# A change to a kernel

A Trainium2 kernel in Tile. Each change is traced through the code before it is run; then its result is given, and at the end why.

## The inputs

From the reference program:

~~~python
kernel_name = 'mk_gnn_resnorm_d1_gnn_r8_bc10ac'
def setup_inputs(seed: int=0):
    np.random.seed(seed)
    _w = jnp.asarray
    def _rec_inputs():
        import jax
        import jax.numpy as jnp
        _gk = jax.random.key(seed)
        x = -0.0008691 + 1 * jax.random.normal(jax.random.fold_in(_gk, 1), (6250, 128), jnp.float32)
        src = jax.random.randint(jax.random.fold_in(_gk, 2), (100000,), 0, 6250, jnp.int32)
        dst = jax.random.randint(jax.random.fold_in(_gk, 3), (100000,), 0, 6250, jnp.int32)
        _o = jnp.argsort(dst, stable=True)
        src = src[_o]
        dst = dst[_o]
        edge_type_2 = jax.random.randint(jax.random.fold_in(_gk, 12), (100000,), 0, 2, jnp.int32)
        return (x, src, dst, edge_type_2)
    x, src, dst, edge_type_2 = _rec_inputs()
    def _L0_gnn_setup():
        import jax, jax.numpy as jnp
        import numpy as np
        IN_DIM = 128
        OUT_DIM = 128
        N_NODES = 1250
        N_EDGES = 80000
        key = jax.random.key(seed)
        ks = jax.random.split(key, 9)
        X = jax.random.normal(ks[0], (N_NODES, IN_DIM), dtype=jnp.float32)
        edge_index = jax.random.randint(ks[1], (2, N_EDGES), 0, N_NODES, dtype=jnp.int64)
        edge_types = jax.random.randint(ks[2], (N_EDGES,), 0, 2, dtype=jnp.int64)
        s = 1.0 / np.sqrt(IN_DIM)
        W_data = jax.random.uniform(ks[3], (OUT_DIM, IN_DIM), minval=-s, maxval=s, dtype=jnp.float32)
        b_data = jax.random.uniform(ks[4], (OUT_DIM,), minval=-s, maxval=s, dtype=jnp.float32)
        W_control = jax.random.uniform(ks[5], (OUT_DIM, IN_DIM), minval=-s, maxval=s, dtype=jnp.float32)
        b_control = jax.random.uniform(ks[6], (OUT_DIM,), minval=-s, maxval=s, dtype=jnp.float32)
        W_self = jax.random.uniform(ks[7], (OUT_DIM, IN_DIM), minval=-s, maxval=s, dtype=jnp.float32)
        b_self = jax.random.uniform(ks[8], (OUT_DIM,), minval=-s, maxval=s, dtype=jnp.float32)
        return {'X': X, 'edge_index': edge_index, 'edge_types': edge_types, 'W_data': W_data, 'b_data': b_data, 'W_control': W_control, 'b_control': b_control, 'W_self': W_self, 'b_self': b_self}
    _L0_gnn_all = _L0_gnn_setup()
    _L0_gnn_in = {k: v for k, v in _L0_gnn_all.items() if k in ('W_data', 'b_data', 'W_control', 'b_control', 'W_self', 'b_self')}
    del _L0_gnn_all
    return {'x': x, 'src': src, 'dst': dst, 'edge_type_2': edge_type_2, 'L0_gnn_W_data': _L0_gnn_in['W_data'], 'L0_gnn_b_data': _L0_gnn_in['b_data'], 'L0_gnn_W_control': _L0_gnn_in['W_control'], 'L0_gnn_b_control': _L0_gnn_in['b_control'], 'L0_gnn_W_self': _L0_gnn_in['W_self'], 'L0_gnn_b_self': _L0_gnn_in['b_self']}
~~~

## The kernel

This version passes the check below. Parts that the changes do not touch are left out, as marked.

~~~python
from contextlib import ExitStack
from math import prod
import concourse.bass as bass
import concourse.tile as tile
from concourse import mybir
from concourse.bass import ds
from concourse.masks import make_identity
from concourse._compat import with_exitstack
F32 = mybir.dt.float32
BF16 = mybir.dt.bfloat16
I32 = mybir.dt.int32
AF = mybir.ActivationFunctionType
ALU = mybir.AluOpType
AX = mybir.AxisListType
SP = mybir.EngineType.SP
ACT = mybir.EngineType.Activation
PSUM = bass.MemoryType.PSUM
DRAM = bass.MemoryType.DRAM
P = 128
D = 128
D3 = 3 * D
N = 6250
E = 100000
NB = 49
NP = NB * P
EPS = 1e-05
BAD = 1e6
def slots_of(edges):
    return -(-int(edges + 3.9 * edges ** 0.5) // P)
WN = 160
EP = 124
KT = 22
WIN = KT * EP
KS = [0, 6, 12, 17, KT]
GROUPS = [1, 2] + [4] * 9
NW = sum(GROUPS)
R = 32
W4 = WN - P
NT = 2 * NB
NS = 25
LIST = 64
EL = 6
BASE = 128.0
GN = 125
NGB = -(-(N - NW * WN) // GN)
GT = [slots_of(16 * min(GN, N - NW * WN - GN * i)) for i in range(NGB)]
GB = 4
NBD = -(-(NW + NGB) // 16) * 16
RH = 4
RL = E // (125 * RH)
class Buf:
    def __init__(self, plan, pool, shape, dtype, name, bufs=1, room=None):
        self.pool, self.shape, self.dtype, self.name, self.bufs, self.room = (
            pool, shape, dtype, name, bufs, room)
        plan.rings.setdefault(name, []).append(self)
        self.users, self.keys, self.tile = [], {}, None
    @property
    def t(self):
        if self.tile is None:
            if self.room is None:
                self.tile = self.pool.tile(self.shape, self.dtype, name=self.name, bufs=self.bufs)
            else:
                p, *dims = self.shape
                t = self.pool.tile([p, self.room], self.dtype, name=self.name, bufs=self.bufs)
                names = "abcd"[: len(dims)]
                sizes = dict(zip(names, dims))
                self.tile = t[:, : prod(dims)].rearrange(
                    f"p ({' '.join(names)}) -> p {' '.join(names)}", **sizes)
        return self.tile
# ... lines 70 to 72 left out
    def __init__(self, alts, due, lat):
        self.alts, self.due, self.lat, self.slack, self.size = alts, due, lat, 0.0, 0
        self.deps, self.after, self.out = [], [], []
class Plan:
    HOP = {"PE": 0.29, "ACT": 0.16, "DVE": 0.14, "POOL": 0.15, "SP": 0.12}
    OWN = {"DVE": 0.06, "ACT": 0.1}
    OTHER = 0.5
    SLACK = dict.fromkeys(("t_raw", "win", "xc", "t_xc", "xr", "xrg", "xb", "out"), 6.0)
    SLACK.update(gl=3.0, packed_b=2.0)
    FROM = 60.0
    BEGIN, RATE, LAND = 1.2, 0.28, 0.8
    def __init__(self):
        self.ops, self.rings = [], {}
    def add(self, engine, dur, fn, due, r=(), w=(), lat=0.0, size=0):
        alts = engine if isinstance(engine, list) else [(engine, dur, fn)]
        op = Op(alts, due, lat)
        op.index, op.size = len(self.ops), size
        kind = [(i[0] if isinstance(i, tuple) else i).name for i in w] or ["out"]
        if engine == "SP" and due > self.FROM:
            op.slack = self.SLACK.get(kind[0], 0.0)
        self.ops.append(op)
        deps = set()
        for items, writes in ((r, False), (w, True)):
            for item in items:
                b, key = item if isinstance(item, tuple) else (item, None)
                for k, (ws, rs) in b.keys.items():
                    if key is None or k is None or k == key:
                        deps.update(ws)
                        if writes:
                            deps.update(rs)
                if writes and key is None:
                    b.keys = {}
                ws, rs = b.keys.setdefault(key, ([], []))
                if writes:
                    b.keys[key] = ([op], [])
                else:
                    rs.append(op)
                if not b.users or b.users[-1] is not op:
                    b.users.append(op)
        deps.discard(op)
        op.deps = list(deps)
        return op
    def since(self, op, engine):
        return op.ready + (0.0 if op.alts[0][0] == engine else self.OTHER)
# ... lines 117 to 137 left out
        def offer(op):
            for e, _, _ in op.alts:
                lists.setdefault(e, []).append(op)
                free.setdefault(e, 0.0)
# ... lines 142 to 183 left out
        for _, _, _, fn in order:
# ... lines 185 to 199 left out
def split(n, parts):
    return [n // parts + (i < n % parts) for i in range(parts)]
@with_exitstack
def kernel_body(ctx, tc, x, xt, edges, w, bias, out):
    nc = tc.nc
    const = ctx.enter_context(tc.tile_pool(name="const", bufs=1))
    total = const.tile([1, 1], I32, name="total")
    with ExitStack() as main:
        sums_over_windows(main, tc, x, xt, edges, w, bias, out, total)
    matched = nc.values_load(total[0:1, 0:1])
    with tc.If(matched != E), ExitStack() as rest:
        sums_over_all(rest, tc, x, xt, edges, w, bias, out)
def dve(cols, rate=1.04):
    return 0.07 + cols * rate / 1000
def act(cols):
    return 0.055 + cols / 1200
def sums_over_windows(ctx, tc, x, xt, edges, w, bias, out, total):
    nc = tc.nc
    V, A, G, T, S = nc.vector, nc.scalar, nc.gpsimd, nc.tensor, nc.sync
    dram = ctx.enter_context(tc.tile_pool(name="dram", bufs=1, space=DRAM))
    const = ctx.enter_context(tc.tile_pool(name="consts", bufs=1))
    work = ctx.enter_context(tc.tile_pool(name="work", bufs=2))
    ps = ctx.enter_context(tc.tile_pool(name="ps", bufs=1, space=PSUM))
    ctx.enter_context(tc.manual_schedule())
    plan = Plan()
    add = plan.add
    table = dram.tile([NT * P, D3], BF16, name="table")
    packed = dram.tile([len(GROUPS), 2, P, NT], BF16, name="packed")
    past = dram.tile([len(GROUPS), 4, R, 4 * NT], BF16, name="past")
    def B(pool, shape, dtype, name, bufs=1, room=None):
        return Buf(plan, pool, shape, dtype, name, bufs, room)
    def C(shape, dtype, name):
        return Buf(plan, const, shape, dtype, name, 1)
    XC = 4 * WN
    T0 = 36.0
    TW = 13.0
    LAT = 0.0
    G0 = 20
    GC = 1.3
    SPD = 0.45
    RP, RA, RS = 1, 14, 0.9
    GAP, LEAD, LF, SF = -6, 110, .3, .018
    r0 = C([125, RH, 1], I32, "r0")
    add("SP", SPD, lambda: S.dma_start(
        r0.t, edges.rearrange("(p h k) c -> p h (k c)", p=125, h=RH)[:, :, 1:2]), -10.0, w=[r0],
# ... lines 245 to 252 left out
    iota_f = C([P, P], F32, "iota_f")
    add("POOL", 0.4, lambda: G.iota(iota_f.t, pattern=[[1, P]], base=0, channel_multiplier=0,
                                    allow_small_or_imprecise_dtypes=True), 0.0, w=[iota_f])
    pid = C([P, 1], F32, "pid")
    add("POOL", 0.2, lambda: G.iota(pid.t, pattern=[[0, 1]], base=0, channel_multiplier=1,
                                    allow_small_or_imprecise_dtypes=True), 0.0, w=[pid])
    def vec(due, cols, fn, r, w, rate=1.04):
        return add("DVE", dve(cols, rate), fn, due, r, w)
    bound_f = C([P, NBD], F32, "bound_f")
    vec(0.1, NW, lambda: V.tensor_scalar_mul(bound_f.t[:, :NW], iota_f.t[:, :NW], float(WN)),
        [iota_f], [(bound_f, 0)])
    vec(0.1, NBD - NW, lambda: V.tensor_scalar(bound_f.t[:, NW:], iota_f.t[:, : NBD - NW], float(GN),
                                          float(NW * WN), op0=ALU.mult, op1=ALU.add),
        [iota_f], [(bound_f, 1)])
    ones = C([P, 1], F32, "ones")
# ... lines 268 to 284 left out
    vec(3, P, lambda: V.tensor_scalar_add(iota1_b.t[:, :P], iota_f.t, 1.0), [iota_f],
        [(iota1_b, 0)])
    vec(3, W4, lambda: V.tensor_scalar_add(iota1_b.t[:, P:], iota_f.t[:, :W4], 1.0 + P),
        [iota_f], [(iota1_b, 1)])
    slot_f = C([P, R], BF16, "slot_f")
    vec(4, R, lambda: V.tensor_scalar_add(slot_f.t, iota_f.t[:, :R], BASE), [iota_f], [slot_f])
    ltri_f = C([P, P], F32, "ltri_f")
    vec(4, P, lambda: V.tensor_scalar(ltri_f.t, iota_f.t[:, :P], pid.t, None, op0=ALU.is_gt),
        [iota_f, pid], [ltri_f])
    ltri = C([P, P], BF16, "ltri")
    vec(6, P, lambda: V.tensor_copy(ltri.t, ltri_f.t), [ltri_f], [ltri])
    tri = C([P, P], BF16, "tri")
    tri_f = C([P, P], F32, "tri_f")
    tri_d = C([P, P], F32, "tri_d")
    pid2 = C([P, 1], F32, "pid2")
    vec(4, 1, lambda: V.tensor_scalar(pid2.t, pid.t, EP - 0.5, -1000.0, op0=ALU.is_gt,
                                      op1=ALU.mult), [pid], [pid2])
    vec(4, 1, lambda: V.tensor_add(pid2.t, pid2.t, pid.t), [pid2, pid], [pid2])
    vec(4, P, lambda: V.tensor_scalar(tri_f.t, iota_f.t[:, :P], pid2.t, None, op0=ALU.is_gt),
# ... lines 304 to 323 left out
        vec(0.3, P, lambda i=i: V.memset(one3.t[R * i : R * i + 1, :], 1.0), [], [one3], 0.3)
    counts = C([P, len(GROUPS) + NGB], F32, "counts")
# ... lines 326 to 335 left out
    def count_rows():
        for h in range(RH):
            T.matmul(row_ps.t[:NBD, 0:1], begun.t[:, h, :], ones.t[:125], start=h == 0,
                     stop=h == RH - 1)
# ... lines 340 to 371 left out
    def load_edges(b, n, out_, due, buf, key, engine, rows=P):
        def fn():
            eng, typ = {"SP": (S, SP), "ACT": (A, ACT), "POOL": (G, mybir.EngineType.Pool)}[engine]
            if b:
                at = nc.values_load(
                    first.t[0:1, b : b + 1], engines=(typ,), min_val=0, max_val=E - n,
                    skip_runtime_bounds_check_because="it counts edges and is held to E - n")
                src = edges[ds(at, n), :]
            else:
                src = edges[:n, :]
            eng.dma_start(out_(), src.rearrange("(p k) c -> p k c", k=n // rows))
        dur = (2.0 if engine == "POOL" else 1.6) if b else SPD
        add(engine, dur, fn, due, [first] if b else [], [(buf, key)], lat=2.0)
# ... lines 385 to 393 left out
    evict = lambda o, src, cols, due, r, w, lat=0.0: add(
        [("ACT", act(cols), lambda: A.copy(o(), src())),
         ("DVE", dve(cols), lambda: V.tensor_copy(o(), src()))], None, None, due, r, w, lat)
    copy = lambda o, src, cols, due, r, w: add(
        [("ACT", 0.1 + cols / 1000, lambda: A.copy(o(), src())),
         ("DVE", 0.11 + cols * 0.00104, lambda: V.tensor_copy(o(), src()))], None, None, due, r, w)
    acopy = lambda o, src, cols, due, r, w: add(
        "ACT", 0.18 + cols / 1000, lambda: A.copy(o(), src()), due, r, w)
    m3 = C([P, NT, D3], BF16, "m3")
    tv = table.rearrange("(b p) c -> p b c", p=P)
    table_b = Buf(plan, None, None, None, "table_b")
    packed_b = Buf(plan, None, None, None, "packed_b")
    past_b = Buf(plan, None, None, None, "past_b")
    hots_all = C([P, KT * max(GROUPS) * NT], BF16, "hots")
    hots_2 = C([P, KT * 2 * NT], BF16, "hots_2")
    m3_key = lambda g: [(m3, (min(g, NS - 1), i)) for i in range(3)]
    MS = 1.3
    LOP = 2
    XB = [12, 12, 12, 13]
# ... lines 413 to 425 left out
    def load_x(q):
        if q in loads:
            c, i, j, q0 = loads[q]
            add("SP", SPD, lambda: S.dma_start(
                xf(c)[:, i * P : j * P], xt[:, q0 * P : (q0 + j - i) * P]),
                -9.0 + 0.5 * q, [], [(xts[c], i)], size=(j - i) * P * D * 4)
    for q in range(NS):
        load_x(q)
    for q in range(NS):
        bs = range(2 * q, min(2 * q + 2, NB))
        nb = len(bs)
        due = 4.0 + MS * q
# ... lines 438 to 445 left out
        for i, b in enumerate(bs):
            c, k, xk = pieces[b]
            def product(i=i, c=c, k=k, mt=mt, nb=nb):
                if i == 0:
                    T.matmul(mt()[:, : 2 * nb * D].rearrange("p (b f) -> p b f", b=nb), one3.t,
                             brows.t[:, None, : 2 * D].to_broadcast([P, nb, 2 * D]), start=True,
                             stop=False, skip_group_check=True)
                T.matmul(mt()[:, 256 * i : 256 * i + 256], xf(c)[:, k * P : k * P + P],
                         w_sb.t[:, : 2 * D], start=False, stop=False, skip_group_check=True)
            add("PE", 0.45 if i else 0.66, product, due + 0.5 * i, [xk, w_sb, one3, brows], [key])
        pv3 = lambda mt=mt, nb=nb: mt()[:, : 2 * nb * D].rearrange("p (t f) -> p t f", f=D)
        mv3 = lambda i, ts=ts: m3.t[:, ts, i * D : (i + 1) * D]
        def less_part(i, mt=mt, mv3=mv3, nb=nb):
            T.matmul(mt()[:, : 2 * nb * D], minus.t, mv3(i), start=False, stop=True,
                     skip_group_check=True)
# ... lines 461 to 466 left out
            add("DVE", dve(n), lambda pv3=pv3, mv3=mv3: V.tensor_sub(mv3(2), pv3(), mv3(1)),
                due + 2.4, [key, (m3, (q, 1))], [(m3, (q, 2))])
# ... lines 469 to 476 left out
    def own(o, lhs, n):
        qs = [(j, min(R, n - R * j)) for j in range(-(-n // R))]
        for j, m in qs:
            T.matmul(o(j, m), lhs(j, m), w_sb.t[:, 2 * D :], start=False, stop=False,
                     skip_group_check=True)
        for j, m in qs:
            T.matmul(o(j, m), one3.t[:, :m], brows.t[:, 2 * D :], start=False, stop=False,
                     skip_group_check=True)
    def close(tag, n0, step, rows, sums_a, block, due, queues=("SP",)):
        nw = len(sums_a)
        nb = nw + bool(block)
        m0 = rows
        xr = B(work, [P, nb, D], F32, "xr" + tag, 2, (GB + (tag == "")) * D)
        h = xr
        pick = lambda ap: ap[n0 : n0 + nw * step, :].rearrange("(b p) f -> p b f", p=step)[:m0]
        late = m3_key(NS - 1)
        add("SP", SPD, lambda: S.dma_start(xr.t[:m0, :nw, :], pick(x)), due - 20, late,
            [(xr, ("x", k)) for k in range(nw)], size=m0 * nw * D * 4)
        mb = R * len(block)
# ... lines 496 to 506 left out
            def mms():
                o = lambda j, m: f.t[R * j : R * j + R, :D]
                for j, (_, bs) in enumerate(block):
                    T.matmul(o(j, R), fold.t, bs.t, start=True, stop=False, skip_group_check=True)
                own(o, lambda j, m: xb.t[:, j, :], mb)
# ... lines 512 to 570 left out
        for j, (at, _) in enumerate(block):
            e = queues[j % len(queues)]
            add(e, 0.1, lambda at=at, j=j, e=e: (A if e == "ACT" else S).dma_start(
                out[at : at + R, :], h.t[R * j : R * j + R, nw, :]), due2 + 2,
                [(h, ("n", nw))], [], lat=2.0)
    def ranks(gi, w0, nw, when, late, step, engines):
        nh = (nw + 1) // 2
        win = B(work, [EP, nw, KT, 3], I32, "win", 2, 4 * KT * 3)
        for i in range(nw):
            load_edges(w0 + i, WIN, lambda i=i: win.t[:, i, :, :], when - 6 + 0.1 * i, win, i,
# ... lines 581 to 584 left out
        wr = lambda b: b.t.rearrange("p k w -> p w k")
        fl = lambda b: b.t.rearrange("p k w d -> p (k w) d")
        f2 = lambda b: b.t.rearrange("p k w -> p (k w)")[:, :, None].to_broadcast([EP, n, 2])
        tag, ro = ("", rm) if gi else ("0", KT)
        F = lambda name, dt=F32: B(work, [EP, KT, nw], dt, name + tag, 1, ro)
        F2 = lambda name: B(work, [EP, KT, nw, 2], BF16, name + tag, 1, 2 * ro)
        rel, lows, inside, far, u, pay = (F(k) for k in ("rel", "low", "inside", "far", "u", "pay"))
        cb, lo = F("cb", I32), F("lo", I32)
        st1, lo1, to1, slot2 = F2("st1"), F2("lo1"), F2("to1"), F2("slot2")
        vec(when, n, lambda: V.tensor_sub(wr(rel), win.t[:, :, :, 1],
                                          wbase.t[:EP, w0 : w0 + nw, None].to_broadcast(sh)),
# ... lines 596 to 609 left out
        tl = when + late - 2
        vec(tl, n, lambda: V.tensor_single_scalar(wr(lo), win.t[:, :, :, 0], 127,
                                                  op=ALU.bitwise_and), [win], [lo])
        vec(tl, 2 * n, lambda: V.tensor_scalar_add(fl(lo1), f2(lo), 1.0), [lo], [lo1])
        copy(lambda: fl(to1), lambda: f2(rel), 2 * n, tl, [rel], [to1])
        vec(tl, n, lambda: V.tensor_add(far.t, cb.t, far.t), [cb, far], [far])
        vec(tl, n, lambda: V.scalar_tensor_tensor(
            wr(pay), wr(far), 128.0, win.t[:, :, :, 0], op0=ALU.mult, op1=ALU.add),
            [win, far], [pay])
        vec(tl, n, lambda: V.scalar_tensor_tensor(
            pay.t, pay.t, 256.0, rel.t, op0=ALU.mult, op1=ALU.add), [pay, rel], [pay])
        wide = nw * NT
        if gi:
            mine = hots_2 if nw < max(GROUPS) else hots_all
            hots = [mine] * 4
            ha = lambda: mine.t[:, : KT * wide].rearrange("p (k w c) -> p k w c", w=nw, c=NT)
            hv = lambda c: ha()[:, KS[c] : KS[c + 1]]
            spans = [(0, KT, ha)]
# ... lines 628 to 639 left out
        slot = F("slot")
# ... lines 641 to 658 left out
            def before(ci=ci):
                for k in range(KS[ci], min(KS[ci + 1], KT - 1)):
                    j = k % 4
                    T.matmul(cnt.t[R * j : R * j + R, :wide], later.t[:EP, R - 1 - k : 2 * R - 1 - k],
                             flat(k, EP), start=k < 4, stop=k + 4 > KT - 2, skip_group_check=True)
# ... lines 664 to 682 left out
            def rank(k0=k0, k1=k1, acc=acc):
                for k in range(k0, k1):
                    for j in range(4):
                        T.matmul(acc.t[R * j : R * j + R, (k - k0) * wide : (k - k0 + 1) * wide],
                                 tri.t[:, R * j : R * j + R], flat(k, P), start=k == k0, stop=True,
                                 skip_group_check=True)
# ... lines 689 to 695 left out
        base, slots = BASE, slot_f
# ... lines 697 to 717 left out
            def scatter(k0=k0, k1=k1, two=two):
                for k in range(k0, k1):
                    for i in range(nw):
                        q = 64 * (i % 2)
                        T.matmul(vv()[q : q + 64, i // 2, :],
                                 two.t[:EP, (k - k0) * nw + i].rearrange("p f r -> p (f r)"),
                                 one(k)[:EP, i, :], start=k == 0 and i < 2, stop=k == KT - 1,
                                 skip_group_check=True)
# ... lines 726 to 731 left out
        def take():
            if both:
                A.copy(vs.t[:, :both], vv()[:, :both])
            if both < nh:
                A.copy(vs.t[:64, both], vv()[:64, both])
        add("ACT", act(nh * NT), take, d2 + 1, [vt], [vs])
        def put():
            if both:
                S.dma_start(packed[gi, :both].rearrange("h p c -> p h c"), vs.t[:, :both])
            if both < nh:
                S.dma_start(packed[gi, both, :64], vs.t[:64, both])
# ... lines 743 to 753 left out
        pv = B(work, [EP, nw, KT], F32, "pv", 1, rm)
        d3 = d2 + 3
        vec(d3, n, lambda: V.scalar_tensor_tensor(
            pv.t, slot.t.rearrange("p k w -> p w k"), base + R - 0.5,
            pay.t.rearrange("p k w -> p w k"), op0=ALU.is_ge, op1=ALU.mult), [slot, pay], [pv])
        m8 = B(work, [EP, nw, 8], F32, "m8", 1, 32)
        for i in range(nw):
            vec(d3, KT, lambda i=i: V.max(m8.t[:, i, :], pv.t[:, i, :]), [pv], [(m8, i)])
        fl8 = B(work, [EP, nw, 8], F32, "fl8", 1, 32)
        n8 = B(work, [EP, nw], F32, "n8", 1, 4)
        n8b = B(work, [EP, nw], BF16, "n8b", 1, 4)
        vec(d3, 8 * nw, lambda: V.tensor_single_scalar(fl8.t, m8.t, 0.5, op=ALU.is_ge), [m8],
            [fl8])
        vec(d3, 8 * nw, lambda: V.tensor_reduce(n8.t, fl8.t, axis=AX.X, op=ALU.add), [fl8], [n8])
        vec(d3, nw, lambda: V.tensor_copy(n8b.t, n8.t), [n8], [n8b])
        sp_ps = low()
        def prefix():
            for j in range(4):
                T.matmul(sp_ps.t[R * j : R * j + R, 0:nw], ltri.t[:EP, R * j : R * j + R], n8b.t,
                         start=True, stop=True, skip_group_check=True)
        add("PE", 0.05, prefix, d3, [ltri, n8b], [sp_ps])
        pos0 = B(work, [EP, nw], F32, "pos0", 1, 4)
        vec(d3, nw, lambda: V.tensor_copy(pos0.t, sp_ps.t[:EP, 0:nw]), [sp_ps], [pos0])
        pos = B(work, [EP, nw * EL, 2], BF16, "pos", 1, 8 * EL)
        s4 = [EP, nw, EL, 2]
        vec(d3, nw * EL * 2, lambda: V.tensor_tensor(
            pos.t.rearrange("p (w e) d -> p w e d", e=EL),
            iota_f.t[:EP, None, :EL, None].to_broadcast(s4),
            pos0.t[:, :, None, None].to_broadcast(s4), op=ALU.add), [pos0, iota_f], [pos])
        hl = B(work, [EP, nw * EL, LIST], BF16, "hl", 1, 4 * EL * LIST)
        h4 = [EP, nw * EL, LIST // 2, 2]
        vec(d3, nw * EL * LIST, lambda: V.tensor_tensor(
            hl.t.rearrange("p e (c d) -> p e c d", d=2),
            iota_b.t[:EP].rearrange("p (c d) -> p c d", d=2)[:, None].to_broadcast(h4),
            pos.t[:, :, None, :].to_broadcast(h4), op=ALU.is_equal), [pos, iota_b], [hl], 0.52)
        ci_ = B(work, [EP, nw, 8], I32, "ci", 1, 32)
        vec(d3, 8 * nw, lambda: V.tensor_copy(ci_.t, m8.t), [m8], [ci_])
        fi = B(work, [EP, nw, 8, 3], I32, "fi", 1, 96)
        for j, (sft, msk) in enumerate(((8, 127), (15, 127), (0, 255))):
            vec(d3, 8 * nw, lambda j=j, sft=sft, msk=msk: V.tensor_scalar(
                fi.t[:, :, :, j], ci_.t, sft, msk, op0=ALU.arith_shift_right,
                op1=ALU.bitwise_and), [ci_], [(fi, j)])
        f4 = B(work, [EP, nw, 8, 3], BF16, "f4", 1, 96)
        vec(d3, 24 * nw, lambda: V.tensor_copy(f4.t, fi.t), [fi], [f4])
        def listed():
            for i in range(nw):
                q = 64 * (i % 2)
                o = 8 + 4 * (i // 2)
                for e in range(EL):
                    T.matmul(sp_ps.t[q : q + 64, o : o + 3], hl.t[:, i * EL + e, :],
                             f4.t[:, i, e, :], start=e == 0, stop=e == EL - 1,
                             skip_group_check=True)
# ... lines 806 to 822 left out
        for pr in range(nh):
# ... lines 824 to 828 left out
            for i in range(2 * pr, min(2 * pr + 2, nw)):
                q = 64 * (i % 2)
                gl = B(work, [P, D3], BF16, "gl", 8)
                add("SP", SPD, lambda gl=gl, sr=sr, q=q: S.dma_start(gl.t[64:], sr.t[q : q + 64]),
                    d3 + 2 + pr, [sr], [(gl, "s")], lat=2.0)
                gls.append(gl)
        bads = B(work, [EP, 3], F32, "bads", 1)
        bad8 = B(work, [EP, 8], F32, "bad8", 1)
        vec(d3 + 3, n, lambda: V.tensor_reduce(bads.t[:, 0:1], slot.t.rearrange("p k w -> p (k w)"),
                                               axis=AX.X, op=ALU.max), [slot], [(bads, 0)])
        vec(d3 + 3, 1, lambda: V.tensor_single_scalar(bads.t[:, 0:1], bads.t[:, 0:1],
                                                      base + BASE - 1.5, op=ALU.is_ge),
            [(bads, 0)], [(bads, 0)])
        vec(d3 + 3, nw, lambda: V.tensor_scalar(
            bad8.t[:, :nw], m8.t[:, :, EL], 0.5, None, op0=ALU.is_ge, op1=ALU.add,
            accum_out=bads.t[:, 1:2]), [m8], [bad8, (bads, 1)])
        vec(d3 + 3, nw, lambda: V.tensor_add(bad8.t[:, :nw], n8.t, pos0.t), [n8, pos0], [bad8])
        vec(d3 + 3, nw, lambda: V.tensor_scalar(
            bad8.t[:, 4 : 4 + nw], bad8.t[:, :nw], LIST + 0.5, None, op0=ALU.is_ge, op1=ALU.add,
            accum_out=bads.t[:, 2:3]), [bad8], [bad8, (bads, 2)])
        nbad = B(work, [EP, 1], F32, "nbad", 1)
        vec(d3 + 3, 3, lambda: V.tensor_reduce(nbad.t, bads.t, axis=AX.X, op=ALU.add), [bads],
            [nbad])
        vec(d3 + 3, 1, lambda: V.scalar_tensor_tensor(
            counts.t[:EP, gi : gi + 1], nbad.t, -BAD, counts.t[:EP, gi : gi + 1], op0=ALU.mult,
            op1=ALU.add), [nbad, (counts, gi)], [(counts, gi)])
        return to_d, gls
    def sums(gi, w0, nw, placed):
        to_d, gls = placed
        xc = B(work, [D, nw * WN], F32, "xc", 2, XC)
# ... lines 859 to 874 left out
                add("DVE", dve(half * NT, 0.335), lambda sp=sp, rs=rs: V.tensor_scalar(
                    sp.t[:, rs], sp.t[:, rs], pid1.t, None, op0=ALU.is_equal), due - 4 + q,
                    [sp, pid1], [sp])
# ... lines 878 to 892 left out
                def stage1(g=g, gp=gp, sp=sp, last=last):
                    for t in range(2 if last else 4):
                        T.matmul(gp.t[R * t : R * t + R, :D3], sp.t[:, :, 4 * g + t],
                                 m3.t[:, 4 * g + t, :], start=True, stop=True)
# ... lines 897 to 905 left out
                def stage2(g=g, gs=gs, a=a, hot2=hot2, last=last):
                    for j in range(4):
                        T.matmul(a.t[R * j : R * j + R, :D3], hot2.t[:, g, R * j : R * j + R],
                                 gs.t, start=g == 0, stop=False, skip_group_check=True)
                    for c in range(3):
                        T.matmul(a.t[R * c : R * c + R, D3:], hot2.t[:, g, P:],
                                 gs.t[:, c * D : (c + 1) * D], start=False, stop=last,
                                 skip_group_check=True)
                add("PE", 0.18, stage2, d + 0.9, [gs, (hot2, (g >= 9) + (g >= 17))], [a])
                if g == 12:
                    def own_a(i=i, a=a, xc=xc):
                        own(lambda j, m: a.t[R * j : R * j + R, :D],
                            lambda j, m: xc.t[:, i * WN + R * j : i * WN + R * j + R], P)
# ... lines 919 to 926 left out
    def gathered(bis, when, step):
        nt, k_ = GT[bis[0]], len(bis)
        n = nt * k_
        gi = len(GROUPS) + bis[0]
# ... lines 931 to 936 left out
        rel, lows, ins, far = (G2(k) for k in ("rel", "lows", "ins", "far"))
        cb, idx = G2("cb", I32), B(work, [P, n], I32, "t_idx", 2, top)
# ... lines 939 to 956 left out
        vec(d, n, lambda: V.scalar_tensor_tensor(
            idx.t.rearrange("p (b k) -> p b k", k=nt), far.t, 128.0, raw.t[:, :, :, 0],
            op0=ALU.mult, op1=ALU.add), [far, raw], [idx])
        vec(d, 2 * n, lambda: V.tensor_tensor(code.t, f2(rel), f2(ins), op=ALU.mult), [rel, ins],
            [code])
        KB = 6
        got = []
        for j, bi in enumerate(bis):
            n0 = NW * WN + bi * GN
            xc = B(work, [D, P], F32, "t_xc", 2)
            start = when + step * nt * j
# ... lines 968 to 970 left out
            for k in range(nt):
                at = start + step * k
                kk = j * nt + k
                if k % KB == 0:
                    kn = min(KB, nt - k)
                    hot = B(work, [P, kn, P], BF16, "t_hot", 2, KB * P)
                    s4 = [P, kn, P // 2, 2]
                    vec(at + 1, kn * P, lambda hot=hot, kk=kk, kn=kn, s4=s4: V.tensor_tensor(
                        hot.t.rearrange("p k (c d) -> p k c d", d=2),
                        iota1_b.t[:, :P].rearrange("p (c d) -> p c d", d=2)[:, None]
                        .to_broadcast(s4), code.t[:, kk : kk + kn, None, :].to_broadcast(s4),
                        op=ALU.is_equal), [code, (iota1_b, 0)], [hot], 0.52)
                m = B(work, [P, D3], BF16, "t_msg", 2)
                add("POOL", GC, lambda m=m, kk=kk: G.indirect_dma_start(
                    out=m.t, out_offset=None, in_=table[:, :],
                    in_offset=bass.IndirectOffsetOnAxis(ap=idx.t[:, kk : kk + 1], axis=0)),
                    at, [idx, table_b], [m], lat=3.0)
                def mm(m=m, hot=hot, k=k, ga=ga):
                    for i in range(-(-nn // R)):
                        T.matmul(ga.t[R * i : R * i + R, :D3], hot.t[:, k % KB, R * i : R * i + R],
                                 m.t, start=k == 0, stop=False, skip_group_check=True)
# ... lines 992 to 998 left out
    w0 = 0
    todo = []
    for gi, nw in enumerate(GROUPS):
# ... lines 1002 to 1005 left out
        else:
            span = nw * TW
            when = max(when + late + 22 * step + GAP, T0 + w0 * TW - LEAD)
            late, step, engines = LF * span, SF * span, ["SP"]
        todo.append((gi, w0, nw, when, late, step, engines))
        w0 += nw
    placed = [ranks(*a) for a in todo]
    held = []
    for gi, w0, nw, *_ in todo:
        got = sums(gi, w0, nw, placed[gi])
        held += [(i * WN + P, bs) for i, _, _, bs in got]
        block, held = (held, []) if gi else ([], held)
# ... lines 1018 to 1041 left out
def sums_over_all(ctx, tc, x, xt, edges, w, bias, out):
    nc = tc.nc
    dram = ctx.enter_context(tc.tile_pool(name="dram_all", bufs=1, space=DRAM))
    const = ctx.enter_context(tc.tile_pool(name="const_all", bufs=1))
    work = ctx.enter_context(tc.tile_pool(name="work_all", bufs=2))
    ps = ctx.enter_context(tc.tile_pool(name="ps_all", bufs=1, space=PSUM))
    EC = 125
    rows = dram.tile([2 * NP, D], F32, name="rows_all")
    own = dram.tile([NP, D], F32, name="own_all")
    sums = dram.tile([N + P, D], F32, name="sums")
    w_sb = const.tile([D, D3], F32, name="w_all")
    nc.sync.dma_start(w_sb, w)
    b_sb = const.tile([1, D3], F32, name="b_all")
    nc.sync.dma_start(b_sb, bias)
    one = const.tile([1, P], F32, name="one_all")
    nc.vector.memset(one, 1.0)
    for b in range(NB):
        xs = work.tile([D, P], F32, name="xs_all")
        nc.sync.dma_start(xs, xt[:, b * P : (b + 1) * P])
        y = ps.tile([P, D3], F32, name="y_all")
        nc.tensor.matmul(y, xs, w_sb, start=True, stop=False)
        nc.tensor.matmul(y, one, b_sb, start=False, stop=True)
        ys = work.tile([P, D3], F32, name="ys_all")
# ... lines 1065 to 1069 left out
    ident = const.tile([P, P], F32, name="ident_all")
    make_identity(nc, ident)
    earlier = const.tile([P, P], F32, name="earlier")
# ... lines 1073 to 1075 left out
    spare = const.tile([P, 1], F32, name="spare")
    nc.gpsimd.iota(spare, pattern=[[0, 1]], base=N, channel_multiplier=1,
                   allow_small_or_imprecise_dtypes=True)
    zero = const.tile([P, D], F32, name="zero")
# ... lines 1080 to 1083 left out
    with tc.For_i(0, E, EC) as i:
        e = work.tile([EC, 3], I32, name="e")
        nc.sync.dma_start(e, edges[ds(i, EC), :])
        far = work.tile([EC, 1], I32, name="far_all")
        nc.vector.tensor_scalar(far, e[:, 2:3], 0.0, float(NP), op0=ALU.not_equal, op1=ALU.mult)
        idx1 = work.tile([EC, 1], I32, name="idx1")
        nc.vector.tensor_add(idx1, far, e[:, 0:1])
        m = work.tile([EC, D], F32, name="m")
# ... lines 1092 to 1095 left out
        to = work.tile([EC, 1], F32, name="to")
        nc.vector.tensor_copy(to, e[:, 1:2])
        to_ps = ps.tile([EC, EC], F32, name="to_ps")
        nc.tensor.transpose(to_ps, to.to_broadcast([EC, EC]), ident[:EC, :EC])
        same = work.tile([EC, EC], F32, name="same")
        nc.vector.tensor_single_scalar(same, to_ps, to, op=ALU.is_equal)
        again = work.tile([EC, EC], F32, name="again")
        n_again = work.tile([EC, 1], F32, name="n_again")
        nc.vector.scalar_tensor_tensor(again, same, 1.0, earlier[:EC, :EC], op0=ALU.mult,
                                       op1=ALU.mult, accum_out=n_again)
        away = work.tile([EC, 1], F32, name="away")
        nc.vector.tensor_sub(away, spare[:EC], to)
        nc.vector.scalar_tensor_tensor(away, n_again, 0.0, away, op0=ALU.is_gt, op1=ALU.mult)
        dest = work.tile([EC, 1], I32, name="dest")
        nc.vector.tensor_add(dest, away, to)
        sum_ps = ps.tile([EC, D], F32, name="sum_ps")
        nc.tensor.matmul(sum_ps, same, m, start=True, stop=True)
        sm = work.tile([EC, D], F32, name="sm")
# ... lines 1114 to 1118 left out
    for b in range(NB):
# ... lines 1120 to 1122 left out
        for name, src in (("s_in", sums), ("o_in", own), ("x_in", x)):
            t = work.tile([P, D], F32, name=name)
            nc.sync.dma_start(t[:n], src[bs, :])
            parts.append(t)
        h = work.tile([P, D], F32, name="h_all")
        nc.vector.tensor_add(h[:n], parts[0][:n], parts[1][:n])
        nc.vector.scalar_tensor_tensor(h[:n], h[:n], 0.0, parts[2][:n], op0=ALU.max, op1=ALU.add)
        st = work.tile([P, 6], F32, name="st_all")
        nc.vector.bn_stats(st[:n], h[:n])
        mv = work.tile([P, 2], F32, name="mv_all")
        nc.vector.bn_aggr(mv[:n], st[:n])
        v = work.tile([P, 4], F32, name="v_all")
# ... lines 1135 to 1144 left out
def kernel(x, src, dst, edge_type_2, L0_gnn_W_data, L0_gnn_b_data, L0_gnn_W_control,
# ... lines 1146 to 1162 left out
    args = [
        nc.dram_tensor(name, a.shape, mybir.dt.from_np(a.dtype), kind="ExternalInput").ap()
        for name, a in arrays.items()
    ]
    args.append(nc.dram_tensor("out_0", (N, D), F32, kind="ExternalOutput").ap())
# ... lines 1168 to 1172 left out
~~~

## The check

Each version is built for the chip and then run in the instruction-level simulator with its race detector on. The run must end, and the outputs must be finite and agree with the reference within bounds. A version can fail by a data race, a semaphore race, a deadlock, NaN or inf, wrong values, a read of memory that it has not written, or a refusal by the build. The simulator fills memory that was never written with NaN and refuses most reads of bytes that still belong to an earlier tile. Tile gives a tile its slot at its first write; tiles of one tag take their slots in the order in which the code first writes them, while other ready work may be reordered; a deadlock over slots is found when the kernel is built.

## Change 1, to the kernel above

~~~diff
--- before.py
+++ after.py
@@ -211,6 +211,8 @@
         sums_over_all(rest, tc, x, xt, edges, w, bias, out)
 def dve(cols, rate=1.04):
     return 0.07 + cols * rate / 1000
+def pool(cols, rate=1.0):
+    return 0.2 + cols * rate / 1000
 def act(cols):
     return 0.055 + cols / 1200
 def sums_over_windows(ctx, tc, x, xt, edges, w, bias, out, total):
@@ -232,13 +234,14 @@
         return Buf(plan, const, shape, dtype, name, 1)
     XC = 4 * WN
     T0 = 36.0
+    DOUBLE = ('lo1', 'to1', 'pay', 'slot', 'slot2', 'pv')
     TW = 13.0
     LAT = 0.0
     G0 = 20
     GC = 1.3
     SPD = 0.45
     RP, RA, RS = 1, 14, 0.9
-    GAP, LEAD, LF, SF = -6, 110, .3, .018
+    GAP, LEAD, LF, SF = -12, 110, .3, .018
     r0 = C([125, RH, 1], I32, "r0")
     add("SP", SPD, lambda: S.dma_start(
         r0.t, edges.rearrange("(p h k) c -> p h (k c)", p=125, h=RH)[:, :, 1:2]), -10.0, w=[r0],
@@ -258,6 +261,10 @@
                                     allow_small_or_imprecise_dtypes=True), 0.0, w=[pid])
     def vec(due, cols, fn, r, w, rate=1.04):
         return add("DVE", dve(cols, rate), fn, due, r, w)
+    def vp(on_pool, due, cols, fn, r, w, rate=1.04, slow=1.0):
+        if on_pool:
+            return add("POOL", pool(cols, slow), lambda: fn(G), due, r, w)
+        return add("DVE", dve(cols, rate), lambda: fn(V), due, r, w)
     bound_f = C([P, NBD], F32, "bound_f")
     vec(0.1, NW, lambda: V.tensor_scalar_mul(bound_f.t[:, :NW], iota_f.t[:, :NW], float(WN)),
         [iota_f], [(bound_f, 0)])
@@ -397,6 +404,8 @@
     copy = lambda o, src, cols, due, r, w: add(
         [("ACT", 0.1 + cols / 1000, lambda: A.copy(o(), src())),
          ("DVE", 0.11 + cols * 0.00104, lambda: V.tensor_copy(o(), src()))], None, None, due, r, w)
+    pcopy = lambda o, src, cols, due, r, w: add(
+        "POOL", pool(cols), lambda: G.tensor_copy(o(), src()), due, r, w)
     acopy = lambda o, src, cols, due, r, w: add(
         "ACT", 0.18 + cols / 1000, lambda: A.copy(o(), src()), due, r, w)
     m3 = C([P, NT, D3], BF16, "m3")
@@ -404,8 +413,6 @@
     table_b = Buf(plan, None, None, None, "table_b")
     packed_b = Buf(plan, None, None, None, "packed_b")
     past_b = Buf(plan, None, None, None, "past_b")
-    hots_all = C([P, KT * max(GROUPS) * NT], BF16, "hots")
-    hots_2 = C([P, KT * 2 * NT], BF16, "hots_2")
     m3_key = lambda g: [(m3, (min(g, NS - 1), i)) for i in range(3)]
     MS = 1.3
     LOP = 2
@@ -486,7 +493,7 @@
         nw = len(sums_a)
         nb = nw + bool(block)
         m0 = rows
-        xr = B(work, [P, nb, D], F32, "xr" + tag, 2, (GB + (tag == "")) * D)
+        xr = B(work, [P, nb, D], F32, "xr" + tag, 2 if tag == "" else 1, (5 if tag == "" else NGB) * D)
         h = xr
         pick = lambda ap: ap[n0 : n0 + nw * step, :].rearrange("(b p) f -> p b f", p=step)[:m0]
         late = m3_key(NS - 1)
@@ -573,6 +580,30 @@
             add(e, 0.1, lambda at=at, j=j, e=e: (A if e == "ACT" else S).dma_start(
                 out[at : at + R, :], h.t[R * j : R * j + R, nw, :]), due2 + 2,
                 [(h, ("n", nw))], [], lat=2.0)
+    m8 = C([EP, NW, 8], F32, "m8")
+    n8b = C([EP, NW], BF16, "n8b")
+    pos_all = C([EP, NW], F32, "pos_all")
+    smax = C([EP, len(GROUPS)], F32, "smax")
+    def count_bad(due):
+        bads = C([EP, 3], F32, "bads")
+        bad = C([EP, 3 * NW], F32, "bad")
+        ng = len(GROUPS)
+        vec(due, ng, lambda: V.tensor_scalar(
+            bad.t[:, :ng], smax.t, BASE + BASE - 1.5, None, op0=ALU.is_ge, op1=ALU.add,
+            accum_out=bads.t[:, 0:1]), [smax], [(bad, 0), (bads, 0)])
+        vec(due, NW, lambda: V.tensor_scalar(
+            bad.t[:, NW : 2 * NW], m8.t[:, :, EL], 0.5, None, op0=ALU.is_ge, op1=ALU.add,
+            accum_out=bads.t[:, 1:2]), [m8], [(bad, 1), (bads, 1)])
+        vec(due, NW, lambda: V.tensor_add(bad.t[:, 2 * NW :], n8b.t, pos_all.t), [n8b, pos_all],
+            [(bad, 2)])
+        vec(due, NW, lambda: V.tensor_scalar(
+            bad.t[:, 2 * NW :], bad.t[:, 2 * NW :], LIST + 0.5, None, op0=ALU.is_ge, op1=ALU.add,
+            accum_out=bads.t[:, 2:3]), [(bad, 2)], [(bad, 2), (bads, 2)])
+        nbad = C([EP, 1], F32, "nbad")
+        vec(due, 3, lambda: V.tensor_reduce(nbad.t, bads.t, axis=AX.X, op=ALU.add), [bads], [nbad])
+        vec(due, 1, lambda: V.scalar_tensor_tensor(
+            counts.t[:EP, 0:1], nbad.t, -BAD, counts.t[:EP, 0:1], op0=ALU.mult, op1=ALU.add),
+            [nbad, (counts, 0)], [(counts, 0)])
     def ranks(gi, w0, nw, when, late, step, engines):
         nh = (nw + 1) // 2
         win = B(work, [EP, nw, KT, 3], I32, "win", 2, 4 * KT * 3)
@@ -586,8 +617,8 @@
         fl = lambda b: b.t.rearrange("p k w d -> p (k w) d")
         f2 = lambda b: b.t.rearrange("p k w -> p (k w)")[:, :, None].to_broadcast([EP, n, 2])
         tag, ro = ("", rm) if gi else ("0", KT)
-        F = lambda name, dt=F32: B(work, [EP, KT, nw], dt, name + tag, 1, ro)
-        F2 = lambda name: B(work, [EP, KT, nw, 2], BF16, name + tag, 1, 2 * ro)
+        F = lambda name, dt=F32: B(work, [EP, KT, nw], dt, name + tag, 1 + (name in DOUBLE), ro)
+        F2 = lambda name: B(work, [EP, KT, nw, 2], BF16, name + tag, 1 + (name in DOUBLE), 2 * ro)
         rel, lows, inside, far, u, pay = (F(k) for k in ("rel", "low", "inside", "far", "u", "pay"))
         cb, lo = F("cb", I32), F("lo", I32)
         st1, lo1, to1, slot2 = F2("st1"), F2("lo1"), F2("to1"), F2("slot2")
@@ -612,15 +643,13 @@
                                                   op=ALU.bitwise_and), [win], [lo])
         vec(tl, 2 * n, lambda: V.tensor_scalar_add(fl(lo1), f2(lo), 1.0), [lo], [lo1])
         copy(lambda: fl(to1), lambda: f2(rel), 2 * n, tl, [rel], [to1])
-        vec(tl, n, lambda: V.tensor_add(far.t, cb.t, far.t), [cb, far], [far])
         vec(tl, n, lambda: V.scalar_tensor_tensor(
-            wr(pay), wr(far), 128.0, win.t[:, :, :, 0], op0=ALU.mult, op1=ALU.add),
-            [win, far], [pay])
+            pay.t, u.t, 128.0, lo.t, op0=ALU.mult, op1=ALU.add), [u, lo], [pay])
         vec(tl, n, lambda: V.scalar_tensor_tensor(
             pay.t, pay.t, 256.0, rel.t, op0=ALU.mult, op1=ALU.add), [pay, rel], [pay])
         wide = nw * NT
         if gi:
-            mine = hots_2 if nw < max(GROUPS) else hots_all
+            mine = B(work, [P, KT * wide], BF16, "hots", 2, KT * max(GROUPS) * NT)
             hots = [mine] * 4
             ha = lambda: mine.t[:, : KT * wide].rearrange("p (k w c) -> p k w c", w=nw, c=NT)
             hv = lambda c: ha()[:, KS[c] : KS[c + 1]]
@@ -756,30 +785,30 @@
         vec(d3, n, lambda: V.scalar_tensor_tensor(
             pv.t, slot.t.rearrange("p k w -> p w k"), base + R - 0.5,
             pay.t.rearrange("p k w -> p w k"), op0=ALU.is_ge, op1=ALU.mult), [slot, pay], [pv])
-        m8 = B(work, [EP, nw, 8], F32, "m8", 1, 32)
         for i in range(nw):
-            vec(d3, KT, lambda i=i: V.max(m8.t[:, i, :], pv.t[:, i, :]), [pv], [(m8, i)])
+            vec(d3, KT, lambda i=i: V.max(m8.t[:, w0 + i, :], pv.t[:, i, :]), [pv], [(m8, w0 + i)])
+        m8g = lambda: m8.t[:, w0 : w0 + nw, :]
+        m8k = [(m8, w0 + i) for i in range(nw)]
         fl8 = B(work, [EP, nw, 8], F32, "fl8", 1, 32)
-        n8 = B(work, [EP, nw], F32, "n8", 1, 4)
-        n8b = B(work, [EP, nw], BF16, "n8b", 1, 4)
-        vec(d3, 8 * nw, lambda: V.tensor_single_scalar(fl8.t, m8.t, 0.5, op=ALU.is_ge), [m8],
+        vec(d3, 8 * nw, lambda: V.tensor_single_scalar(fl8.t, m8g(), 0.5, op=ALU.is_ge), m8k,
             [fl8])
-        vec(d3, 8 * nw, lambda: V.tensor_reduce(n8.t, fl8.t, axis=AX.X, op=ALU.add), [fl8], [n8])
-        vec(d3, nw, lambda: V.tensor_copy(n8b.t, n8.t), [n8], [n8b])
+        vec(d3, 8 * nw, lambda: V.tensor_reduce(n8b.t[:, w0 : w0 + nw], fl8.t, axis=AX.X, op=ALU.add), [fl8],
+            [(n8b, gi)])
         sp_ps = low()
         def prefix():
             for j in range(4):
-                T.matmul(sp_ps.t[R * j : R * j + R, 0:nw], ltri.t[:EP, R * j : R * j + R], n8b.t,
+                T.matmul(sp_ps.t[R * j : R * j + R, 0:nw], ltri.t[:EP, R * j : R * j + R],
+                         n8b.t[:, w0 : w0 + nw],
                          start=True, stop=True, skip_group_check=True)
-        add("PE", 0.05, prefix, d3, [ltri, n8b], [sp_ps])
-        pos0 = B(work, [EP, nw], F32, "pos0", 1, 4)
-        vec(d3, nw, lambda: V.tensor_copy(pos0.t, sp_ps.t[:EP, 0:nw]), [sp_ps], [pos0])
+        add("PE", 0.05, prefix, d3, [ltri, (n8b, gi)], [sp_ps])
+        pos0 = lambda: pos_all.t[:, w0 : w0 + nw]
+        vec(d3, nw, lambda: V.tensor_copy(pos0(), sp_ps.t[:EP, 0:nw]), [sp_ps], [(pos_all, gi)])
         pos = B(work, [EP, nw * EL, 2], BF16, "pos", 1, 8 * EL)
         s4 = [EP, nw, EL, 2]
         vec(d3, nw * EL * 2, lambda: V.tensor_tensor(
             pos.t.rearrange("p (w e) d -> p w e d", e=EL),
             iota_f.t[:EP, None, :EL, None].to_broadcast(s4),
-            pos0.t[:, :, None, None].to_broadcast(s4), op=ALU.add), [pos0, iota_f], [pos])
+            pos0()[:, :, None, None].to_broadcast(s4), op=ALU.add), [(pos_all, gi), iota_f], [pos])
         hl = B(work, [EP, nw * EL, LIST], BF16, "hl", 1, 4 * EL * LIST)
         h4 = [EP, nw * EL, LIST // 2, 2]
         vec(d3, nw * EL * LIST, lambda: V.tensor_tensor(
@@ -787,7 +816,7 @@
             iota_b.t[:EP].rearrange("p (c d) -> p c d", d=2)[:, None].to_broadcast(h4),
             pos.t[:, :, None, :].to_broadcast(h4), op=ALU.is_equal), [pos, iota_b], [hl], 0.52)
         ci_ = B(work, [EP, nw, 8], I32, "ci", 1, 32)
-        vec(d3, 8 * nw, lambda: V.tensor_copy(ci_.t, m8.t), [m8], [ci_])
+        vec(d3, 8 * nw, lambda: V.tensor_copy(ci_.t, m8g()), m8k, [ci_])
         fi = B(work, [EP, nw, 8, 3], I32, "fi", 1, 96)
         for j, (sft, msk) in enumerate(((8, 127), (15, 127), (0, 255))):
             vec(d3, 8 * nw, lambda j=j, sft=sft, msk=msk: V.tensor_scalar(
@@ -832,26 +861,9 @@
                 add("SP", SPD, lambda gl=gl, sr=sr, q=q: S.dma_start(gl.t[64:], sr.t[q : q + 64]),
                     d3 + 2 + pr, [sr], [(gl, "s")], lat=2.0)
                 gls.append(gl)
-        bads = B(work, [EP, 3], F32, "bads", 1)
-        bad8 = B(work, [EP, 8], F32, "bad8", 1)
-        vec(d3 + 3, n, lambda: V.tensor_reduce(bads.t[:, 0:1], slot.t.rearrange("p k w -> p (k w)"),
-                                               axis=AX.X, op=ALU.max), [slot], [(bads, 0)])
-        vec(d3 + 3, 1, lambda: V.tensor_single_scalar(bads.t[:, 0:1], bads.t[:, 0:1],
-                                                      base + BASE - 1.5, op=ALU.is_ge),
-            [(bads, 0)], [(bads, 0)])
-        vec(d3 + 3, nw, lambda: V.tensor_scalar(
-            bad8.t[:, :nw], m8.t[:, :, EL], 0.5, None, op0=ALU.is_ge, op1=ALU.add,
-            accum_out=bads.t[:, 1:2]), [m8], [bad8, (bads, 1)])
-        vec(d3 + 3, nw, lambda: V.tensor_add(bad8.t[:, :nw], n8.t, pos0.t), [n8, pos0], [bad8])
-        vec(d3 + 3, nw, lambda: V.tensor_scalar(
-            bad8.t[:, 4 : 4 + nw], bad8.t[:, :nw], LIST + 0.5, None, op0=ALU.is_ge, op1=ALU.add,
-            accum_out=bads.t[:, 2:3]), [bad8], [bad8, (bads, 2)])
-        nbad = B(work, [EP, 1], F32, "nbad", 1)
-        vec(d3 + 3, 3, lambda: V.tensor_reduce(nbad.t, bads.t, axis=AX.X, op=ALU.add), [bads],
-            [nbad])
-        vec(d3 + 3, 1, lambda: V.scalar_tensor_tensor(
-            counts.t[:EP, gi : gi + 1], nbad.t, -BAD, counts.t[:EP, gi : gi + 1], op0=ALU.mult,
-            op1=ALU.add), [nbad, (counts, gi)], [(counts, gi)])
+        vec(d3 + 3, n, lambda: V.tensor_reduce(smax.t[:, gi : gi + 1],
+                                               slot.t.rearrange("p k w -> p (k w)"),
+                                               axis=AX.X, op=ALU.max), [slot], [(smax, gi)])
         return to_d, gls
     def sums(gi, w0, nw, placed):
         to_d, gls = placed
@@ -959,7 +971,7 @@
             op0=ALU.mult, op1=ALU.add), [far, raw], [idx])
         vec(d, 2 * n, lambda: V.tensor_tensor(code.t, f2(rel), f2(ins), op=ALU.mult), [rel, ins],
             [code])
-        KB = 6
+        KB = 2
         got = []
         for j, bi in enumerate(bis):
             n0 = NW * WN + bi * GN
@@ -973,14 +985,14 @@
                 kk = j * nt + k
                 if k % KB == 0:
                     kn = min(KB, nt - k)
-                    hot = B(work, [P, kn, P], BF16, "t_hot", 2, KB * P)
+                    hot = B(work, [P, kn, P], BF16, "t_hot", 1, KB * P)
                     s4 = [P, kn, P // 2, 2]
                     vec(at + 1, kn * P, lambda hot=hot, kk=kk, kn=kn, s4=s4: V.tensor_tensor(
                         hot.t.rearrange("p k (c d) -> p k c d", d=2),
                         iota1_b.t[:, :P].rearrange("p (c d) -> p c d", d=2)[:, None]
                         .to_broadcast(s4), code.t[:, kk : kk + kn, None, :].to_broadcast(s4),
                         op=ALU.is_equal), [code, (iota1_b, 0)], [hot], 0.52)
-                m = B(work, [P, D3], BF16, "t_msg", 2)
+                m = B(work, [P, D3], BF16, "t_msg", 1)
                 add("POOL", GC, lambda m=m, kk=kk: G.indirect_dma_start(
                     out=m.t, out_offset=None, in_=table[:, :],
                     in_offset=bass.IndirectOffsetOnAxis(ap=idx.t[:, kk : kk + 1], axis=0)),
@@ -1010,6 +1022,7 @@
         todo.append((gi, w0, nw, when, late, step, engines))
         w0 += nw
     placed = [ranks(*a) for a in todo]
+    count_bad(T0 + NW * TW - 40)
     held = []
     for gi, w0, nw, *_ in todo:
         got = sums(gi, w0, nw, placed[gi])
~~~

### Trace

1. The hunks in order.
- `pool`, `vp`, `pcopy`: new helpers; no printed line calls them.
- `DOUBLE`, `GAP` from -6 to -12: ring depths and due times.
- `hots_all`, `hots_2` removed from `consts`.
- `xr`: bufs 1 and room `NGB * D` for a tag other than "".
- New constants `m8` [124, 39, 8] F32, `n8b` [124, 39] BF16, `pos_all`, `smax`, and `count_bad` with `bads`, `bad`, `nbad`, `counts[:, 0]`.
- `F`, `F2`: two slots for lo1, to1, pay, slot, slot2.
- `pay` is built from `u` and `lo`; the add into `far` is removed.
- `mine` becomes a `work` ring named "hots" with bufs 2.
- `m8`, `n8b`, `pos0` become slices `w0 : w0 + nw`; F32 `n8` and its copy are removed, and `tensor_reduce` writes `n8b` directly.
- The per-group bad count shrinks to one max into `smax`.
- `KB` 2; `t_hot` and `t_msg` bufs 1.
- `count_bad(T0 + NW * TW - 40)` is called once.

2. Constants. NW = 1 + 2 + 36 = 39, NW * WN = 6240, N - 6240 = 10, NGB = ceil(10/125) = 1. GT = [slots_of(160)] = ceil(int(160 + 49.3)/128) = ceil(209/128) = 2. NT = 98, len(GROUPS) = 11. The `w0` values run 0, 1, 3, 7, ..., 35, and the last slice is 35:39, inside 39.

3. The new reduce. Before: `V.tensor_reduce(n8.t, fl8.t, axis=AX.X, op=ALU.add)` into F32, then `V.tensor_copy(n8b.t, n8.t)`. After: `V.tensor_reduce(n8b.t[:, w0 : w0 + nw], fl8.t, axis=AX.X, op=ALU.add)`, with `n8b = C([EP, NW], BF16, "n8b")`. Are the values hurt? `fl8` holds 0 or 1 over 8 elements, so each sum is 0 to 8, exact in bf16. Is the instruction legal for the builder? It is an add-reduction whose destination has a 2-byte type, which is low-precision accumulation, a check of the builder that is named among the refusals. Every other printed add-reduce and `accum_out` writes F32: `nbad`, `bads`, `n_again`. The two-step form of the earlier version, F32 sum and then a cast, had exactly the shape that keeps an accumulation out of bf16. The diff adds no flag or context that permits low precision, while the kernel does state its waivers elsewhere (`allow_small_or_imprecise_dtypes=True`, `skip_group_check=True`). A check on dtypes does not see that the sums are small. The Trainium skill does not say how this check is worded. The line is emitted for every group, gi = 0 first, when the plan calls its `fn`. Finding: a likely refusal while the kernel is traced.

4. Alignment of the slices. For gi = 1, `n8b.t[:, 1:3]` starts 2 bytes into the row; for gi = 2, 6 bytes. The Trainium skill, "SBUF — State Buffer", requires a start at a multiple of the element size, 2 bytes for bf16, so both the DVE write and the moving operand of `prefix` meet it. The `prefix` operands stay bf16 on both sides, K = 124, output `sp_ps.t[R * j : R * j + R, 0:nw]` in PSUM.

5. Space, per partition. Old hots: 22 * 4 * 98 * 2 = 17248 bytes plus 22 * 2 * 98 * 2 = 8624, together 25872. New: 2 * 17248 = 34496, growth 8624.
- `DOUBLE`, taking `rm` as 4 * KT = 88 (its line is left out): pay and slot 352 each, lo1, to1, slot2 352 each, 1760; the "0" tags add 5 * 88 = 440. `pv` is made by `B` with bufs 1 and is unaffected.
- New constants: `m8` 1248, `n8b` 78, `pos_all` 156, `smax` 44, `bad` 468, about 2000, less about 200 of removed work tiles.
- Savings: `t_hot` 2 * 768 * 2 = 3072 down to 256 * 2 = 512, 2560; `t_msg` 768; the tagged `xr` 2 * 512 * 4 = 4096 down to 512, 3584.
Growth of about 12600 against savings of 6912 leaves some 5.7 KiB more. The total cannot be formed, since many allocations are in left-out lines; an overflow would also be a refusal by the build.

6. `xr` room. With a tag other than "", `nb * D` must fit `NGB * D` = 128, so nb = 1 is needed. One gathered block exists (NGB = 1). For tag "" the room is 5 * D, equal to the old (4 + 1) * D. The calls of `close` are in left-out lines.

7. "hots" as a ring. `B(work, [P, KT * wide], BF16, "hots", 2, ...)` gives each of groups 1 to 10 a fresh tile; widths are 22 * 196 = 4312 for gi = 1 and 8624 after, within the room 8624. Who writes all rows? `rank` reads `flat(k, P)`, 128 partitions, while `before` reads `flat(k, EP)`, 124. If rows 124 to 127 were filled only once for the old constants, a fresh tile would hold unwritten or stale bytes there, and groups 3 onward would reuse the slots of groups 1 and 2. The removed hunk shows no memset beside `hots_all`, and the diff touches none. The writers are in lines 628 to 682, left out, so this stays open.

8. `pay`. New: pay = (u * 128 + lo) * 256 + rel, with lo = src & 127. Old: ((cb + far) * 128 + src) * 256 + rel. The unpacking takes bits 8 to 14, 15 to 21 and 0 to 7, so the forms agree when u = cb + far + (src >> 7). The writer of `u` is in lines 596 to 609, left out. The plan orders the read through `[u, lo]`, and `lo` is written two DVE steps earlier under `[lo]`. An I32 `lo` as second input is converted to fp32, and 97 * 32768 + 32767 is below 2^24.

9. `count_bad`. `bad[:, :11]`, `[39:78]` and `[78:117]` are each written before any read; columns 11 to 38 are neither written nor read. `bads` columns 0, 1, 2 are written by three `accum_out`, and `[bads]` without a key waits on all of them. `[smax]`, `[m8]`, `[n8b, pos_all]` without keys wait on every keyed write, all added earlier by `placed = [ranks(*a) ...]`. All 39 columns of `m8`, `n8b`, `pos_all` and 11 of `smax` are covered. The penalty lands in `counts[:EP, 0:1]` under key `(counts, 0)`, added before the final sum. `tensor_add` of bf16 and F32 writes F32, both inputs from partition 0.

10. Removed waits. The old block read `slot`, `m8`, `n8`, `pos0`; `slot` keeps a reader in the `smax` reduce, and the others are no longer reused across groups.

11. Single slots in `gathered`. nt = 2, KB = 2: one `t_hot` tile at k = 0, kn = 2. `t_msg` at k = 1 waits for `mm` of k = 0, which needs only `hot`, the first `m` and `ga`; no cycle forms among printed lines. The ring handling of the plan is in lines 117 to 183, left out.

12. Ranking. First: the add-reduce into BF16 `n8b`, emitted on every schedule and met at build time before anything runs. Second, possible: SBUF growth of about 5.7 KiB, also at build. Third, possible only in simulation: rows 124 to 127 of fresh "hots" tiles, and the meaning of `u`. The forecast is a refusal by the build for low-precision accumulation.

Verdict before the run: the build refuses it (chance of passing: 12 in 100).

### Result

The version was refused by the build.

~~~text
ValueError: Not accumulating in float32! This might be a precision bug. Fix or silence `with nc.allow_low_precision(reason=...):`
  line 208, in kernel_body: sums_over_windows(main, tc, x, xt, edges, w, bias, out, total)
  line 1054, in sums_over_windows: plan.run()
  line 185, in run: fn()
  line 795, in <lambda>: vec(d3, 8 * nw, lambda: V.tensor_reduce(n8b.t[:, w0 : w0 + nw], fl8.t, axis=AX.X, op=ALU.add), [fl8],
~~~

## Trying a fix

Step 3 of the trace found this fault. "Not accumulating in float32!" is raised at line 795, the add-reduce of `fl8` into the BF16 slice of `n8b`, run by `plan.run()`. A repair can sum into F32 and cast afterwards, because `prefix` needs BF16; the other printed add-reductions already write F32.

~~~diff
--- before.py
+++ after.py
@@ -793,6 +793,7 @@
         vec(d3, 8 * nw, lambda: V.tensor_single_scalar(fl8.t, m8g(), 0.5, op=ALU.is_ge), m8k,
             [fl8])
-        vec(d3, 8 * nw, lambda: V.tensor_reduce(n8b.t[:, w0 : w0 + nw], fl8.t, axis=AX.X, op=ALU.add), [fl8],
-            [(n8b, gi)])
+        n8 = B(work, [EP, nw], F32, "n8", 1, 4)
+        vec(d3, 8 * nw, lambda: V.tensor_reduce(n8.t, fl8.t, axis=AX.X, op=ALU.add), [fl8], [n8])
+        vec(d3, nw, lambda: V.tensor_copy(n8b.t[:, w0 : w0 + nw], n8.t), [n8], [(n8b, gi)])
         sp_ps = low()
         def prefix():
~~~

The reduction writes F32, so the refusal at line 795 goes, and the cast is exact for sums 0 to 8. The key `(n8b, gi)` still orders `prefix` and `count_bad` behind the cast. The ring `n8` adds only 16 bytes of data per partition. Still hidden may be the SBUF growth of step 5, unwritten rows 124 to 127 of the fresh "hots" tiles, or another meaning of `u`; a pass is somewhat likelier than not. Chance of passing: 62 in 100.

The patched version was refused by the build.

~~~text
ValueError: Not enough space for pool "work" with 122.8125 kb per partition, max_allocated=0 in MemoryType.SB. There was 121.84375 kb per partition left
  Pool allocated at kernel.py:223
  line 1183, in kernel: kernel_body(tc, *args)
~~~

### A second try, on top of the first

The first fault is gone: line 795 is no longer refused, and the build now reports the overflow that step 5 held possible. Pool "work" wants 122.8125 kb against 121.84375 kb left, 992 bytes too much; the 16 bytes of `n8` cannot explain that. The change set it off by making "hots" a two-slot ring and doubling the `DOUBLE` tags. A repair has to find 992 bytes without giving up that overlap. Slots that nothing can use are the place: the tags ending in "0" serve only gi = 0, so five second slots of 88 bytes are idle, and with NGB = 1 `t_xc` (512 bytes) and `t_idx` are likely made once each. In `consts`, 156 bytes of `bad` can be shared, because its first third is scratch.

~~~diff
--- before.py
+++ after.py
@@ -587,5 +587,5 @@
     def count_bad(due):
         bads = C([EP, 3], F32, "bads")
-        bad = C([EP, 3 * NW], F32, "bad")
+        bad = C([EP, 2 * NW], F32, "bad")
         ng = len(GROUPS)
         vec(due, ng, lambda: V.tensor_scalar(
@@ -595,9 +595,9 @@
             bad.t[:, NW : 2 * NW], m8.t[:, :, EL], 0.5, None, op0=ALU.is_ge, op1=ALU.add,
             accum_out=bads.t[:, 1:2]), [m8], [(bad, 1), (bads, 1)])
-        vec(due, NW, lambda: V.tensor_add(bad.t[:, 2 * NW :], n8b.t, pos_all.t), [n8b, pos_all],
-            [(bad, 2)])
+        vec(due, NW, lambda: V.tensor_add(bad.t[:, :NW], n8b.t, pos_all.t), [n8b, pos_all],
+            [(bad, 0)])
         vec(due, NW, lambda: V.tensor_scalar(
-            bad.t[:, 2 * NW :], bad.t[:, 2 * NW :], LIST + 0.5, None, op0=ALU.is_ge, op1=ALU.add,
-            accum_out=bads.t[:, 2:3]), [(bad, 2)], [(bad, 2), (bads, 2)])
+            bad.t[:, :NW], bad.t[:, :NW], LIST + 0.5, None, op0=ALU.is_ge, op1=ALU.add,
+            accum_out=bads.t[:, 2:3]), [(bad, 0)], [(bad, 0), (bads, 2)])
         nbad = C([EP, 1], F32, "nbad")
         vec(due, 3, lambda: V.tensor_reduce(nbad.t, bads.t, axis=AX.X, op=ALU.add), [bads], [nbad])
@@ -618,6 +618,7 @@
         f2 = lambda b: b.t.rearrange("p k w -> p (k w)")[:, :, None].to_broadcast([EP, n, 2])
         tag, ro = ("", rm) if gi else ("0", KT)
-        F = lambda name, dt=F32: B(work, [EP, KT, nw], dt, name + tag, 1 + (name in DOUBLE), ro)
-        F2 = lambda name: B(work, [EP, KT, nw, 2], BF16, name + tag, 1 + (name in DOUBLE), 2 * ro)
+        twice = lambda name: 2 if gi and name in DOUBLE else 1
+        F = lambda name, dt=F32: B(work, [EP, KT, nw], dt, name + tag, twice(name), ro)
+        F2 = lambda name: B(work, [EP, KT, nw, 2], BF16, name + tag, twice(name), 2 * ro)
         rel, lows, inside, far, u, pay = (F(k) for k in ("rel", "low", "inside", "far", "u", "pay"))
         cb, lo = F("cb", I32), F("lo", I32)
@@ -949,5 +950,5 @@
         G2 = lambda name, dt=F32: B(work, [P, k_, nt], dt, "t_" + name, 1, top)
         rel, lows, ins, far = (G2(k) for k in ("rel", "lows", "ins", "far"))
-        cb, idx = G2("cb", I32), B(work, [P, n], I32, "t_idx", 2, top)
+        cb, idx = G2("cb", I32), B(work, [P, n], I32, "t_idx", 1, top)
         code = B(work, [P, n, 2], BF16, "t_code", 2, 2 * top)
         d = when - 8
@@ -977,5 +978,5 @@
         for j, bi in enumerate(bis):
             n0 = NW * WN + bi * GN
-            xc = B(work, [D, P], F32, "t_xc", 2)
+            xc = B(work, [D, P], F32, "t_xc", 1)
             start = when + step * nt * j
             add("SP", SPD, lambda xc=xc, n0=n0: S.dma_start(xc.t[:, :nn], xt[:, n0 : n0 + nn]),
~~~

Without padding the savings are 440 for the five "0" tags, 512 for `t_xc`, 156 for `bad` and a little for `t_idx`: at least 1108 bytes against 992. Key `(bad, 0)` orders the sharing, and the add overwrites all 39 columns. The margin is thin, and a second gathered block would wait for the single slots, but NGB is 1. Unwritten rows of "hots" and the meaning of `u` remain untested. Chance of passing: 66 in 100.

The patched version passed the check.

The run confirms that an F32 sum with a BF16 cast clears the refusal and that the savings make pool "work" fit; simulated only, the patched version was not run on a chip. The patch cures both faults, giving up the one-instruction reduce for a copy per group. That `t_xc` and `t_idx` are made once rests partly on left-out calls, and no saving was tested alone. `DOUBLE` still lists "pv" without effect.

## Why change 1 failed

Two rules decide, and the builder's messages report a breach of each. An add-reduction may not accumulate into BF16 unless a waiver surrounds it; before the change the sum was F32 and only a copy narrowed it. A pool must fit in what earlier pools leave, and a tag takes its slot count times its largest tile. The earlier kernel fitted, with `hots_all` and `hots_2` as single constants and one slot for the tags in `DOUBLE`; the two-slot "hots" alone takes 8624 bytes more.

On a chip. The build refuses this version, so no program exists and nothing reaches a chip.

The trace in hindsight. Step 3 decided the first refusal, by the right cause. The space doubt of step 5, ranked second in step 12, was also a real fault: it showed once the reduce was mended.

Step 1 is false in listing `pool`, `vp` and `pcopy` together with "no printed line calls them": `vp` and `pcopy` both call `pool`; only those two have no printed caller. Step 3 calls the check one "named among the refusals", but the check as printed names a refusal by the build without naming this cause. The net growth in steps 5 and 12 is about 5700 bytes, which is 5.6 KiB, not 5.7.

Steps 5 (`rm` taken as 88), 6, 7, 8, 9 (the final sum of `counts`) and 11 rested on left-out lines. The patched version keeps the `pay` built from `u` and `lo`, the `xr` room and the single `t_hot` and `t_msg` slots, so none of these made it fail the check.

To carry over. When a change alters an add-reduce, as by merging it with its cast, check the dtype of its destination: the builder refuses an unwaived add-reduce into BF16, however small and exact the sums are. When a change adds slots or constants, total the pools, and give no second slot to a tag that is used once.
